# A change to a kernel

A Trainium2 kernel in raw Bass. Each change is traced through the code before it is run; then its result is given, and at the end why.

## The inputs

From the reference program:

~~~python
kernel_name = 'mk_xattn_ffn_d2_seqx_r4_1cfae7'
~~~

The reference program's inputs, by name, type and shape:

~~~text
x: float32 [4, 512, 512]
ctx_1024: float32 [4, 512, 256]
L0_xattn_Wq: float32 [128, 256]
L0_xattn_bq: float32 [128]
L0_xattn_Wk: float32 [128, 256]
L0_xattn_bk: float32 [128]
L0_ffn_w_router: float32 [512]
L0_ffn_wq: float32 [512, 2048]
L0_ffn_bq: float32 [2048]
L0_ffn_wk: float32 [512, 1024]
L0_ffn_bk: float32 [1024]
L0_ffn_wv: float32 [512, 1024]
L0_ffn_bv: float32 [1024]
L0_ffn_wo: float32 [2048, 512]
L0_ffn_w_gate: float32 [512, 2048]
L0_ffn_w_up: float32 [512, 2048]
L0_ffn_w_down: float32 [2048, 512]
L0_ffn_ln1_w: float32 [512]
L0_ffn_ln2_w: float32 [512]
L1_xattn_Wq: float32 [512, 512]
L1_xattn_bq: float32 [512]
L1_xattn_Wk: float32 [256, 512]
L1_xattn_bk: float32 [512]
L1_xattn_Wv: float32 [256, 512]
L1_xattn_bv: float32 [512]
L1_xattn_Wkv_dca: float32 [256, 1024]
L1_xattn_bkv_dca: float32 [1024]
L1_xattn_qn_w: float32 [32]
L1_xattn_qn_b: float32 [32]
L1_xattn_kn_w: float32 [32]
L1_xattn_kn_b: float32 [32]
L1_xattn_kn_dca_w: float32 [32]
L1_xattn_kn_dca_b: float32 [32]
L1_xattn_Wo: float32 [512, 512]
L1_xattn_bo: float32 [512]
L1_ffn_gate_w: float32 [512, 32]
L1_ffn_w_gate: float32 [32, 512, 352]
L1_ffn_w_up: float32 [32, 512, 352]
L1_ffn_w_down: float32 [32, 352, 512]
L1_ffn_sw_gate: float32 [512, 704]
L1_ffn_sw_up: float32 [512, 704]
L1_ffn_sw_down: float32 [704, 512]
~~~

## The kernel

This version passes the check below. Parts that the changes do not touch are left out, as marked.

~~~python
import math
from contextlib import ExitStack
import numpy as np
import concourse.bass as bass
from concourse import mybir
F32 = mybir.dt.float32
F32R = mybir.dt.float32r
I32 = mybir.dt.int32
U32 = mybir.dt.uint32
ALU = mybir.AluOpType
ACT = mybir.ActivationFunctionType
AX = mybir.AxisListType
P = 128
B, S, D = 4, 512, 512
TOK = B * S
NT = TOK // P
JT = S // P
CC = D // P
CTX = 256
KC = CTX // P
class Core:
# ... lines 22 to 27 stand in the diff
    return made
def end_stage(nc, c):
    with nc.Block() as block:
        @block.gpsimd
        def _(pool):
            nc.clear_and_free_semaphores(c.of_stage)
    c.of_stage = []
class Chain:
    def __init__(self, eng, sem, base=0):
        self.eng, self.sem, self.n, self.base = eng, sem, 0, base
# ... lines 38 to 44 left out
def load_constants(nc, c):
    with ExitStack() as stack:
        ctx_rows = sbuf(nc, stack, "ctx_rows", [P, 2, JT, CTX])
        const_loaded, ctx_even, ctx_odd, turned, copied = sems(
            nc, c, "c_", "const_loaded ctx_even ctx_odd turned copied")
        ctx_loaded = [ctx_even, ctx_odd]
        block = stack.enter_context(nc.Block())
# ... lines 52 to 72 left out
        def _(act):
            for b in range(B):
                act.wait_ge(turned, b + 1)
                for k in range(KC):
                    last = nc.scalar.copy(c.ctxT[:, b, k, :], c.bank[2 * (b % 2) + k][:])
                last.then_inc(copied, 1)
def map_attention(nc, c):
    with ExitStack() as stack:
# ... lines 81 to 94 left out
        w_loaded, w_turned, w_copied = sems(nc, c, "a_", "w_loaded w_turned w_copied")
        x_loaded = sems(nc, c, "a_", " ".join(f"x_loaded{b}" for b in range(B)))
        var_ready, rstd_ready, xln_ready, xln_turned, xlnT_ready = sems(
            nc, c, "a_", "var_ready rstd_ready xln_ready xln_turned xlnT_ready")
        qk_ready, qkT_ready, energy_ready, max_ready, exp_ready, prob_ready = sems(
            nc, c, "a_", "qk_ready qkT_ready energy_ready max_ready exp_ready prob_ready")
        prob_turned, attT_ready, mixed, added, dve_chain = sems(
            nc, c, "a_", "prob_turned attT_ready mixed added dve_chain")
        block = stack.enter_context(nc.Block())
# ... lines 104 to 165 left out
        def _(act):
# ... lines 167 to 176 left out
            def copy_att(b):
                act.wait_ge(prob_turned, b + 1)
                for k in range(CC):
                    last = nc.scalar.copy(attT[:, b % 2, k, :], c.bank[ATT_T[k]][:])
                last.then_inc(attT_ready, 1)
            def copy_xln(b):
                act.wait_ge(xln_turned, b + 1)
                for k in range(CC):
                    last = nc.scalar.copy(xlnT[:, k, :], c.bank[XLN_T[k]][:])
                last.then_inc(xlnT_ready, 1)
            act.wait_ge(w_turned, 1)
            for s in range(2):
                last = nc.scalar.copy(wT[:, s], c.bank[s][:, 0:CTX].rearrange("p (k d) -> p k d", k=KC))
# ... lines 190 to 271 left out
        last = nc.vector.bn_aggr(mv[:, t, :], c.stats[:, t, :])
# ... lines 273 to 275 left out
def token_choice_ffn(nc, c):
    CAP = S // 8
    GROUPS = B * CAP // P
    DH = 128
    HALF = DH // 2
    KVH = 8
    QH = 2
    HEAD_COLS = (QH + 2) * DH
    SLOTS = GROUPS * P
    INNER = 2048
    with ExitStack() as kept:
        slot_hot_T = sbuf(nc, kept, "b_slot_hot_T", [P, NT, P])
        picked = sbuf(nc, kept, "b_picked", [P, GROUPS, D])
        x1 = sbuf(nc, kept, "b_x1", [P, GROUPS, D])
        angle = sbuf(nc, kept, "b_angle", [P, GROUPS, 3, HALF])
        gate = sbuf(nc, kept, "b_gate", [P, GROUPS])
        hT = sbuf(nc, kept, "b_hT", [P, CC, SLOTS])
        ln_w = sbuf(nc, kept, "b_ln_w", [P, 2, CC])
# ... lines 294 to 299 stand in the diff
            rstd = sbuf(nc, stack, "b_rstd", [P, NT])
            w_router = sbuf(nc, stack, "b_w_router", [P, D])
            score = sbuf(nc, stack, "b_score", [P, NT])
            shift = sbuf(nc, stack, "b_shift", [P, NT])
            of_batch = sbuf(nc, stack, "b_of_batch", [B, S])
            left = sbuf(nc, stack, "b_left", [B, S])
            best = sbuf(nc, stack, "b_best", [B, CAP // 8, 8])
            picks = sbuf(nc, stack, "b_picks", [B, S])
            ones = sbuf(nc, stack, "b_ones", [B, S])
# ... lines 309 to 314 left out
            router_loaded, loaded, var_ready, rstd_ready, shift_ready, row_ready, score_ready, scores_turned, ones_set = sems(
                nc, c, "b_", "router_loaded loaded var_ready rstd_ready shift_ready row_ready score_ready scores_turned ones_set")
            slots_found, slots_turned, hot_ready, gathered, hot_turned, chain_dve, gate_ready, gate_exp = sems(
                nc, c, "b_", "slots_found slots_turned hot_ready gathered hot_turned chain_dve gate_ready gate_exp")
            block = stack.enter_context(nc.Block())
            @block.sync
            def _(sp):
                sp.dma_start(w_router[:], c.dram["L0_ffn_w_router"].partition_broadcast(P)).then_inc(router_loaded, 16)
                for dst, src in ((slot_base[:], c.dram["i_slot_base"]), (iota[:], c.dram["i_count"]),
# ... lines 324 to 326 left out
                    sp.dma_start(dst, src, allow_slow_non_contiguous=True).then_inc(loaded, 16)
                for k in range(CC):
                    rows = slice(k * P, (k + 1) * P)
                    for src, at, cols in ((c.dram["L0_ffn_wq"], 0, QH * DH), (c.dram["L0_ffn_wk"], QH * DH, DH),
                                          (c.dram["L0_ffn_wv"], (QH + 1) * DH, DH)):
                        sp.dma_start(w_heads[:, k, :, at:at + cols],
                                     src[rows, :].rearrange("p (h n) -> p h n", n=cols)).then_inc(heads_loaded, 16)
# ... lines 334 to 339 left out
            def _(dve):
# ... lines 341 to 370 left out
                for g in range(GROUPS):
                    last = nc.vector.tensor_copy(gate[:, g:g + 1], c.bank[2 + g][:, DH:DH + 1])
                last.then_inc(gate_ready, 1)
                for g in range(GROUPS):
                    nc.vector.tensor_copy(picked[:, g, :], c.bank[g][:])
                    nc.vector.tensor_copy(x1[:, g, :], c.bank[g][:])
# ... lines 377 to 379 left out
                chain.link(nc.vector.tensor_scalar(gate[:], gate[:], 1.0, None, ALU.add))
                nc.vector.reciprocal(gate[:], gate[:])
            @block.scalar
            def _(act):
# ... lines 384 to 389 left out
                nc.scalar.activation(gate[:], gate[:], ACT.Exp, scale=-1.0).then_inc(gate_exp, 1)
                act.wait_ge(hot_turned, 1)
                for q in range(4):
                    nc.scalar.copy(slot_hot_T[:, 4 * q:4 * q + 4, :], c.bank[4 + q][:].rearrange("p (t s) -> p t s", t=4))
# ... lines 394 to 422 left out
        def rms_turned(stack, pre, row, sq, which):
            ms = sbuf(nc, stack, pre + "ms", [P, GROUPS])
            squared, ms_ready, r_ready, row_ready, turned, hT_ready, chained = sems(
                nc, c, pre, "squared ms_ready r_ready row_ready turned hT_ready chained")
            def on_act(act):
                for g in range(GROUPS):
                    nc.scalar.activation(sq[:, g, :], row[:, g, :], ACT.Square, accum_out=ms[:, g:g + 1]).then_inc(squared, 1)
                act.wait_ge(turned, 1)
                for k in range(CC):
                    last = nc.scalar.mul(hT[:, k, :], c.bank[k // 2][:, (k % 2) * SLOTS:(k % 2 + 1) * SLOTS], ln_w[:, which, k:k + 1])
                last.then_inc(hT_ready, 1)
            def on_dve(dve):
                dve.wait_ge(squared, GROUPS)
                nc.vector.tensor_scalar(ms[:], ms[:], 1.0 / D, 1e-6, ALU.mult, ALU.add).then_inc(ms_ready, 1)
                dve.wait_ge(r_ready, 1)
                for g in range(GROUPS):
                    last = nc.vector.tensor_scalar(sq[:, g, :], row[:, g, :], ms[:, g:g + 1], None, ALU.mult)
                last.then_inc(row_ready, 1)
            def on_pool(pool):
                pool.wait_ge(ms_ready, 1)
                nc.gpsimd.tensor_tensor(ms[:], ms[:], c.minus_half[:, 0:GROUPS], ALU.pow).then_inc(r_ready, 1)
            def on_pe(pe):
                pe.wait_ge(row_ready, 1)
                for k in range(CC):
                    for g in range(GROUPS):
                        last = nc.tensor.transpose(c.bank[k // 2][:, (k % 2) * SLOTS + g * P:(k % 2) * SLOTS + (g + 1) * P],
# ... lines 449 to 455 stand in the diff
            causal = sbuf(nc, stack, "b_causal", [P, GROUPS * SLOTS])
            qkv = sbuf(nc, stack, "b_qkv", [P, 2, GROUPS, HEAD_COLS])
            turn = sbuf(nc, stack, "b_turn", [P, GROUPS, QH + 1, DH])
            qk = sbuf(nc, stack, "b_qk", [P, GROUPS, QH + 1, DH])
            qT = sbuf(nc, stack, "b_qT", [P, QH, SLOTS])
            kT = sbuf(nc, stack, "b_kT", [P, SLOTS])
            prob = sbuf(nc, stack, "b_prob", [P, QH, GROUPS * SLOTS])
            probT = sbuf(nc, stack, "b_probT", [P, GROUPS, QH * SLOTS])
            oT = sbuf(nc, stack, "b_oT", [P, QH * SLOTS])
            nmax = sbuf(nc, stack, "b_nmax", [P, QH * GROUPS])
            rsum = sbuf(nc, stack, "b_rsum", [P, QH * GROUPS])
            wo_even, wo_odd, bias_loaded, projected, biased_ready, qk_ready, qk_turned, qkT_ready = sems(
                nc, c, "b_", "wo_even wo_odd bias_loaded projected biased_ready qk_ready qk_turned qkT_ready")
            scored, max_ready, exp_ready, prob_ready, prob_turned, probT_ready, valued, oT_ready, out_ready, added = sems(
                nc, c, "b_", "scored max_ready exp_ready prob_ready prob_turned probT_ready valued oT_ready out_ready added")
# ... lines 471 to 477 stand in the diff
                for src, at, cols in ((c.dram["L0_ffn_bq"], 0, QH * DH), (c.dram["L0_ffn_bk"], QH * DH, DH),
                                      (c.dram["L0_ffn_bv"], (QH + 1) * DH, DH)):
                    sp.dma_start(bias[:, :, at:at + cols],
                                 src.partition_broadcast(P).rearrange("p (h n) -> p h n", n=cols)).then_inc(bias_loaded, 16)
                sp.dma_start(causal[:], c.dram["i_causal"]).then_inc(bias_loaded, 16)
                for h in range(KVH):
                    if h >= 2:
# ... lines 485 to 490 stand in the diff
            @block.vector
            def _(dve):
                rms_dve(dve)
                dve.wait_ge(bias_loaded, 4 * 16)
                def rotate(h, par):
                    dve.wait_ge(projected, h + 1)
                    for g in range(GROUPS):
                        last = nc.vector.tensor_tensor(qkv[:, par, g, :].unsqueeze(1), c.bank[g][:].unsqueeze(1),
                                                       bias[:, bass.ds(h, 1), :], ALU.add)
                    last.then_inc(biased_ready, 1)
                    dve.wait_ge(biased_ready, h + 1)
                    rows = qkv[:, par, :, 0:(QH + 1) * DH]
                    cos = angle[:, :, 0:1, :].broadcast_to((P, GROUPS, 2 * (QH + 1), HALF))
                    nc.vector.tensor_tensor(qk[:].rearrange("p g h (a d) -> p g (h a) d", a=2),
                                            rows.rearrange("p g (n d) -> p g n d", d=HALF), cos, ALU.mult)
                    for half, which in ((0, 2), (1, 1)):
                        other = rows.rearrange("p g (h a d) -> p g h a d", a=2, d=HALF)[:, :, :, 1 - half, :]
# ... lines 508 to 512 left out
                def add_out(h):
                    dve.wait_ge(out_ready, h + 1)
                    for g in range(GROUPS):
                        last = nc.vector.tensor_tensor(x1[:, g, :], x1[:, g, :], c.bank[6 + g][:], ALU.add)
                    last.then_inc(added, 1)
                def a_head(h, par, first=False, last_head=False):
# ... lines 519 to 529 left out
                    nc.vector.tensor_tensor(flat, flat, rsum[:].unsqueeze(2).broadcast_to((P, QH * GROUPS, SLOTS)),
# ... lines 531 to 538 left out
                with dve.Fori(1, KVH // 2 - 1) as n:
# ... lines 540 to 545 left out
            def _(act):
                rms_act(act)
                with act.Fori(0, KVH) as h:
                    act.wait_ge(qk_turned, h + 1)
                    nc.scalar.copy(qT[:].rearrange("p q s -> p (q s)"), c.bank[2][:])
                    nc.scalar.copy(kT[:], c.bank[3][:, 0:SLOTS]).then_inc(qkT_ready, 1)
                    act.wait_ge(max_ready, h + 1)
                    for n in range(QH * GROUPS):
                        q, g = divmod(n, GROUPS)
                        part = prob[:, q, g * SLOTS:(g + 1) * SLOTS]
                        last = nc.scalar.activation(part, part, ACT.Exp, bias=nmax[:, n:n + 1], accum_out=rsum[:, n:n + 1])
                    last.then_inc(exp_ready, 1)
                    act.wait_ge(prob_turned, h + 1)
                    for n in range(GROUPS):
                        last = nc.scalar.copy(probT[:, n, :], c.bank[4 + n][:])
                    last.then_inc(probT_ready, 1)
                    act.wait_ge(valued, h + 1)
                    nc.scalar.copy(oT[:], c.bank[2][:]).then_inc(oT_ready, 1)
            @block.tensor
            def _(pe):
                rms_pe(pe)
                pe.wait_ge(heads_loaded, 3 * CC * 16)
                def project(h, first=False):
                    if not first:
                        pe.wait_ge(biased_ready, h)
                    for g in range(GROUPS):
                        for k in range(CC):
                            last = nc.tensor.matmul(c.bank[g][:], hT[:, k, g * P:(g + 1) * P], w_heads[:, k, bass.ds(h, 1), :],
                                                    start=(k == 0), stop=(k == CC - 1))
                    last.then_inc(projected, 1)
                def out(h, par, loads, first=False):
# ... lines 577 to 580 left out
                    for g in range(GROUPS):
                        for q in range(QH):
                            last = nc.tensor.matmul(c.bank[6 + g][:], oT[:, q * SLOTS + g * P:q * SLOTS + (g + 1) * P],
                                                    w_o[:, par, q, :], start=(q == 0), stop=(q == QH - 1))
                    last.then_inc(out_ready, 1)
                def a_head(h, par, loads=1, first=False, second=False, last_head=False):
# ... lines 587 to 589 left out
                    for g in range(GROUPS):
                        for q in range(QH):
                            nc.tensor.transpose(c.bank[2][:, q * SLOTS + g * P:q * SLOTS + (g + 1) * P], qk[:, g, q, :], c.ident[:])
# ... lines 593 to 595 left out
                    for q in range(QH):
                        for g in range(GROUPS):
                            last = nc.tensor.matmul(c.bank[4 + q][:, g * SLOTS:(g + 1) * SLOTS], qT[:, q, g * P:(g + 1) * P],
# ... lines 599 to 605 left out
                    for q in range(QH):
                        for g in range(GROUPS):
                            for n in range(GROUPS):
                                last = nc.tensor.transpose(c.bank[4 + n][:, q * SLOTS + g * P:q * SLOTS + (g + 1) * P],
                                                           prob[:, q, g * SLOTS + n * P:g * SLOTS + (n + 1) * P], c.ident[:])
                    last.then_inc(prob_turned, 1)
                    pe.wait_ge(probT_ready, h + 1)
                    for n in range(GROUPS):
                        last = nc.tensor.matmul(c.bank[2][:], qkv[:, par, n, (QH + 1) * DH:(QH + 2) * DH], probT[:, n, :],
                                                start=(n == 0), stop=(n == GROUPS - 1))
                    last.then_inc(valued, 1)
                project(0, first=True)
                a_head(0, 0, first=True)
                a_head(1, 1, second=True)
                with pe.Fori(1, KVH // 2 - 1) as n:
                    a_head(n * 2, 0, n)
                    a_head(n * 2 + 1, 1, n + 1)
                a_head(KVH - 2, 0, KVH // 2 - 1)
                a_head(KVH - 1, 1, KVH // 2, last_head=True)
# ... lines 625 to 665 stand in the diff
                chain.link(nc.vector.tensor_tensor(x1[:], x1[:], picked[:], ALU.subtract))
                for g in range(GROUPS):
                    last = nc.vector.tensor_scalar(x1[:, g, :], x1[:, g, :], gate[:, g:g + 1], None, ALU.mult)
                last.then_inc(diff_ready, 1)
                for t in range(NT):
                    dve.wait_ge(spread, t + 1)
                    nc.vector.tensor_tensor(c.X[:, t, :], c.X[:, t, :], c.bank[t % 8][:], ALU.add).then_inc(landed, 1)
                    if t > 0:
                        row_stats(nc, dve, c, t - 1, landed, t)
# ... lines 675 to 724 stand in the diff
                        pe.wait_ge(landed, t - 7)
                    nc.tensor.matmul(c.bank[t % 8][:], slot_hot_T[:, t, :], x1[:, t // (NT // GROUPS), :],
                                     start=True, stop=True).then_inc(spread, 1)
X_H = 16
X_HD = D // X_H
X_LAST = 16
def project_heads(nc, c):
    H, HD, LAST = X_H, X_HD, X_LAST
    MAIN = S - LAST
    SCALE = HD ** -0.5
    with ExitStack() as stack:
# ... lines 736 to 746 left out
        rows = sbuf(nc, stack, "x_rows", [P, JT, D])
# ... lines 748 to 756 left out
        q_loaded, loaded, kv_loaded, affine_loaded, var_ready, rstd_ready, rows_ready, rows_turned, rowsT_ready, ctx_ready = sems(
            nc, c, "x_", "q_loaded loaded kv_loaded affine_loaded var_ready rstd_ready rows_ready rows_turned rowsT_ready ctx_ready")
        q_weights_ready, kv_weights_ready, q_done, kv_done, q_copied, k_copied, hvar_ready, hrstd_ready, squared, dve_chain = sems(
            nc, c, "x_", "q_weights_ready kv_weights_ready q_done kv_done q_copied k_copied hvar_ready hrstd_ready squared dve_chain")
        q_scaled, k_scaled, zeroed, stored_even, stored_odd = sems(
            nc, c, "x_", "q_scaled k_scaled zeroed stored_even stored_odd")
        stored = [stored_even, stored_odd]
        block = stack.enter_context(nc.Block())
# ... lines 765 to 769 left out
        def _(sp):
            end = slice(P - LAST, P)
# ... lines 772 to 774 left out
            for dst, src in (
# ... lines 776 to 779 left out
                sp.dma_start(dst, src).then_inc(loaded, 16)
# ... lines 781 to 787 left out
            for n, at, rows_, name in ((0, 0, slice(0, P), "qn_w"), (0, 1, slice(0, P), "qn_b"),
                                       (1, 0, slice(0, P), "kn_w"), (1, 1, slice(0, P), "kn_b"),
                                       (2, 0, slice(0, P - LAST), "kn_w"), (2, 1, slice(0, P - LAST), "kn_b"),
                                       (2, 0, end, "kn_dca_w"), (2, 1, end, "kn_dca_b")):
                sp.dma_start(affine[rows_, n, at, :], c.dram["L1_xattn_" + name].partition_broadcast(
# ... lines 793 to 800 left out
        def _(pool):
# ... lines 802 to 805 left out
            with pool.Fori(0, B) as b:
# ... lines 807 to 811 left out
        def _(dve):
            chain = Chain(dve, dve_chain)
            norm_rows_into(nc, dve, chain, c, mv, rstd, var_ready, rstd_ready, 1e-5)
            def write_rows(b):
                for j in range(JT):
                    t = b * JT + j
                    last = nc.vector.tensor_scalar(rows[:, j, :], c.X[:, t, :], mv[:, t, 0:1], rstd[:, t:t + 1],
                                                   ALU.subtract, ALU.mult)
# ... lines 820 to 824 left out
            def finish(b, a, tile, scaled):
# ... lines 826 to 828 left out
                for at, op in enumerate((ALU.mult, ALU.add)):
                    if a == 0:
                        last = nc.vector.tensor_tensor(heads, heads, affine[:, 0, at, :].unsqueeze(1).broadcast_to((P, JT * H, HD)), op)
                    else:
                        most = tile[:, 0:JT - 1, :].rearrange("p j (h d) -> p (j h) d", d=HD)
                        nc.vector.tensor_tensor(most, most, affine[:, 1, at, :].unsqueeze(1).broadcast_to((P, (JT - 1) * H, HD)), op)
                        end = by_head(tile[:, JT - 1, :])
                        last = nc.vector.tensor_tensor(end, end, affine[:, 2, at, :].unsqueeze(1).broadcast_to((P, H, HD)), op)
                    if at == 0:
# ... lines 838 to 884 left out
        def _(act):
            for b in range(B):
# ... lines 887 to 890 left out
                nc.scalar.copy(ctx_last[:, :, P - LAST:P], c.ctxT[:, b, :, MAIN:S]).then_inc(ctx_ready, 1)
# ... lines 892 to 938 left out
E_ = 32
TOPK = 6
EG = 4
EPG = E_ // EG
M = 352
# ... lines 944 to 950 left out
def hold_routing(nc, c, stack):
# ... lines 952 to 957 left out
    c.w_gate = sbuf(nc, stack, "f_w_gate", [P, CC, E_])
    c.iota = sbuf(nc, stack, "f_iota", [P, E_])
    c.part = sbuf(nc, stack, "f_part", [P, 1])
# ... lines 961 to 963 left out
    at = 0
# ... lines 965 to 987 left out
class Choice:
# ... lines 989 to 993 left out
        self.hot, self.member, self.rows = c.hot[:, :, of, :], c.member[:, of, :], c.hs[:, of, :]
# ... lines 995 to 1010 left out
    def find_top(self):
        nc, link = self.nc, self.link
        kept = self.best.unsqueeze(3).broadcast_to((P, self.n, EG, EPG))
# ... lines 1014 to 1031 left out
    def mark_hot(self):
        shape = (P, self.n, E_)
# ... lines 1034 to 1041 left out
def context_attention(nc, c):
    H, HD, LAST = X_H, X_HD, X_LAST
# ... lines 1044 to 1046 left out
    GROUPS = B * GPB
    LAST_P = P - LAST
    PAIRS = 2 * JT
    KINDS = ("q", "k")
    with ExitStack() as stack:
# ... lines 1052 to 1066 left out
        high = [sbuf(nc, stack, f"y_{a}_high", [P, 3, S], F32R) for a in KINDS]
        low = [sbuf(nc, stack, f"y_{a}_low", [P, 3, S], F32R) for a in KINDS]
# ... lines 1069 to 1074 left out
        const_loaded, w_loaded, zeros_set, zeros_stored, sel_ready, blank_set = sems(
            nc, c, "y_", "const_loaded w_loaded zeros_set zeros_stored sel_ready blank_set")
        rows_even, rows_odd, v_even, v_odd = sems(nc, c, "y_", "rows_even rows_odd v_even v_odd")
        q_turned, k_turned, q_high, k_high, q_exact, k_exact, q_low, k_low = sems(
            nc, c, "y_", "q_turned k_turned q_high k_high q_exact k_exact q_low k_low")
        scored, max_ready, nmax_turned, nmaxT_ready, shifted, exp_ready, added_two, added_three = sems(
            nc, c, "y_", "scored max_ready nmax_turned nmaxT_ready shifted exp_ready added_two added_three")
        summed, sums_ready, inverted, scales_ready, main_valued, last_valued, main_scaled, last_scaled = sems(
            nc, c, "y_", "summed sums_ready inverted scales_ready main_valued last_valued main_scaled last_scaled")
        mixed, out_ready, added = sems(nc, c, "y_", "mixed out_ready added")
        stats_ready, var_ready, rstd_ready, rows_ready, rows_turned, rowsT_ready, gated, logitsT_ready, logits_turned, exped = sems(
            nc, c, "y_", "stats_ready var_ready rstd_ready rows_ready rows_turned rowsT_ready gated logitsT_ready logits_turned exped")
        choice_loaded, set_loaded, choice_chain, weighed = sems(nc, c, "y_", "choice_loaded set_loaded choice_chain weighed")
# ... lines 1088 to 1097 left out
        def _(sp):
# ... lines 1099 to 1101 left out
            def load_rows(g):
                for kind, name in enumerate(("d_xq", "d_xk")):
                    sp.dma_start(row[kind][:, g % 2], of_group(name, g)).then_inc(rows_loaded[g % 2], 16)
# ... lines 1105 to 1120 left out
            sp.dma_start(c.w_gate[:], c.dram["L1_ffn_gate_w"].rearrange("(k p) n -> p k n", p=P)).then_inc(choice_loaded, 16)
            for dst, src in ((c.iota[:], c.dram["i_iota"][:, 0:E_]), (c.part[:], c.dram["i_part"]),
                             (c.earlier[:], c.dram["i_earlier"]), (c.steps_of[:], c.dram["i_steps"])):
                sp.dma_start(dst, src).then_inc(choice_loaded, 16)
            sp.wait_ge(zeros_set, 1)
            for g in range(GROUPS):
                if g + 2 < GROUPS:
                    for kind in range(2):
                        sp.wait_ge(turned[kind], g + 1)
# ... lines 1130 to 1137 left out
            for kind in range(2):
                sp.wait_ge(turned[kind], GROUPS)
                sp.wait_ge(low_ready[kind], GROUPS)
# ... lines 1141 to 1149 left out
        def _(pool):
            nc.gpsimd.memset(v_last[:], 0.0).then_inc(blank_set, 1)
            nc.gpsimd.memset(zeros[:], 0.0).then_inc(zeros_set, 1)
            def low_part(g, kind):
                pool.wait_ge(exact_ready[kind], g + 1)
                pool.wait_ge(high_ready[kind], g + 1)
                if g >= 3:
                    pool.wait_ge(shifted, (g - 2) * JT)
                nc.gpsimd.tensor_tensor(low[kind][:, g % 3, :], exact[kind][:], high[kind][:, g % 3, :].bitcast(F32),
                                        ALU.subtract).then_inc(low_ready[kind], 1)
# ... lines 1160 to 1168 left out
            def mix(g):
                pool.wait_ge(main_scaled, g + 1)
                pool.wait_ge(last_scaled, g + 1)
                if g // GPB >= 2:
                    pool.wait_ge(out_ready, (g // GPB - 1) * JT)
# ... lines 1174 to 1198 left out
        def _(dve):
# ... lines 1200 to 1226 left out
            def add_out(t):
                dve.wait_ge(out_ready, t + 1)
# ... lines 1229 to 1239 left out
            def norm_row(t):
# ... lines 1241 to 1249 left out
                nc.vector.tensor_scalar(c.hs[:, t, 0:D], c.X[:, t, :], c.mv[:, t, 0:1], c.rstd[:, t:t + 1],
                                        ALU.subtract, ALU.mult).then_inc(rows_ready, 1)
# ... lines 1252 to 1302 left out
        def _(act):
            def split(g, kind):
                act.wait_ge(turned[kind], g + 1)
                if g >= 3:
                    act.wait_ge(shifted, (g - 2) * JT)
                nc.scalar.copy(high[kind][:, g % 3, :], FIRST).then_inc(high_ready[kind], 1)
                if g >= 1:
                    act.wait_ge(low_ready[kind], g)
                nc.scalar.copy(exact[kind][:], FIRST).then_inc(exact_ready[kind], 1)
            def copy_nmaxT(g):
                act.wait_ge(nmax_turned, g + 1)
                nc.scalar.copy(nmaxT[:], FIRST).then_inc(nmaxT_ready, 1)
# ... lines 1315 to 1334 left out
            def copy_rowsT(b):
# ... lines 1336 to 1338 left out
                if b >= 2:
                    act.wait_ge(gated, 1)
                for k in range(CC):
                    act.wait_ge(rows_turned, b * CC + k + 1)
                    nc.scalar.copy(rowsT[HELD[b]][k], c.bank[k]).then_inc(rowsT_ready, 1)
            def turn_of(n, of):
                act.wait_ge(gated, n + 1)
                nc.scalar.copy(c.logitsT[of, :], LOGITS_T[of, :]).then_inc(logitsT_ready, 1)
# ... lines 1347 to 1359 left out
        def _(pe):
            def turn_rows(g, kind):
# ... lines 1362 to 1364 left out
                last.then_inc(turned[kind], 1)
            def scores(g, n):
# ... lines 1367 to 1372 left out
                for h in (h0, h0 + 1):
                    at = slice(h * HD, (h + 1) * HD)
# ... lines 1375 to 1382 left out
            def shifted_scores(g, n):
# ... lines 1384 to 1390 left out
                for part in range(4):
                    for h in range(HPG):
                        at = slice(h * HD, (h + 1) * HD)
# ... lines 1394 to 1431 left out
            def project(t):
# ... lines 1433 to 1439 left out
                last.then_inc(out_ready, 1)
            pe.wait_ge(sel_ready, 1)
            for g in range(2):
                for kind in range(2):
                    if g > 0 or kind > 0:
                        pe.wait_ge(exact_ready[1 - kind], g + kind)
# ... lines 1446 to 1457 left out
            def gate(batches):
# ... lines 1459 to 1463 left out
                last.then_inc(gated, 1)
# ... lines 1465 to 1543 left out
def routed_ffn(nc, c):
    ME = 3
# ... lines 1546 to 1549 left out
    with ExitStack() as stack:
        hs, gu_in, d_in, iota, part, steps_of = c.hs, c.gu_in, c.d_in, c.iota, c.part, c.steps_of
# ... lines 1552 to 1559 left out
        picked = [sbuf(nc, stack, f"e_picked{n}", [P, TOPK]) for n in range(2)]
# ... lines 1561 to 1564 left out
        mid = [sbuf(nc, stack, f"e_mid{n}", [P, M]) for n in range(2)]
        midT_high = sbuf(nc, stack, "e_midT_high", [P, ME, P], F32R)
        midT_low = sbuf(nc, stack, "e_midT_low", [P, ME, P], F32R)
# ... lines 1568 to 1579 left out
        members_ready, counted, expert_ready, expert_turned, dve_chain, slots_ready, table_ready, ones_set, tri_loaded = sems(
            nc, c, "r_", "members_ready counted expert_ready expert_turned dve_chain slots_ready table_ready ones_set tri_loaded")
        weights_ready, counts_taken, choice_ready = sems(nc, c, "r_", "weights_ready counts_taken choice_ready")
        scattered = sems(nc, c, "e_", " ".join(f"scattered{n}" for n in range(SCATTERS)))
        gathered = sems(nc, c, "e_", " ".join(f"gathered{n}" for n in range(GATHERS)))
        row_even, row_odd, y_even, y_odd, weight_taken, x_stored, set_high = sems(
            nc, c, "e_", "row_even row_odd y_even y_odd weight_taken x_stored set_high")
        row_loaded, y_stored = [row_even, row_odd], [y_even, y_odd]
        gate_loaded, up_loaded, down_loaded, arrivals_seen, high_ready, gate_split, up_split, down_split = sems(
            nc, c, "e_", "gate_loaded up_loaded down_loaded arrivals_seen high_ready gate_split up_split down_split")
        row_turned, rowT_high_ready, rowT_low_ready, gate_done, up_done, silu_ready, mid_ready, mid_turned = sems(
            nc, c, "e_", "row_turned rowT_high_ready rowT_low_ready gate_done up_done silu_ready mid_ready mid_turned")
        midT_high_ready, midT_low_ready, down_done, y_copied = sems(
# ... lines 1593 to 1601 left out
        def _(sp):
            def load(n, gate, up, down):
                sp.wait_ge(gate_split, n)
                sp.dma_start(gu_in[:, :, 0:M], gate.rearrange("(k p) n -> p k n", p=P)).then_inc(gate_loaded, 16)
                sp.wait_ge(up_split, n)
                sp.dma_start(gu_in[:, :, M:2 * M], up.rearrange("(k p) n -> p k n", p=P)).then_inc(up_loaded, 16)
                sp.wait_ge(down_split, n)
                sp.dma_start(d_in[:, 0:2, :], down[0:2 * P, :].rearrange("(k p) n -> p k n", p=P)).then_inc(down_loaded, 16)
                sp.dma_start(d_in[0:LAST_M, 2, :], down[2 * P:M, :]).then_inc(down_loaded, 16)
# ... lines 1611 to 1631 left out
        def _(pool):
            def arrived(sem, n):
                pool.wait_ge(sem, n)
                pool.nop().then_inc(arrivals_seen, 1)
            def split_down(par, highs):
# ... lines 1637 to 1640 left out
                nc.gpsimd.tensor_tensor(d_low[0:LAST_M, par, 2, :], d_in[0:LAST_M, 2, :],
                                        d_high[0:LAST_M, par, 2, :].bitcast(F32), ALU.subtract).then_inc(down_split, 1)
            def split(n, par, place, done=None):
# ... lines 1644 to 1650 left out
                nc.gpsimd.tensor_tensor(gu_low[:, par, :, 0:M], gu_in[:, :, 0:M], gu_high[:, par, :, 0:M].bitcast(F32),
                                        ALU.subtract).then_inc(gate_split, 1)
                pool.wait_ge(high_ready, 3 * place + 1)
                nc.gpsimd.tensor_tensor(gu_low[:, par, :, M:2 * M], gu_in[:, :, M:2 * M],
                                        gu_high[:, par, :, M:2 * M].bitcast(F32), ALU.subtract).then_inc(up_split, 1)
# ... lines 1656 to 1663 left out
            nc.gpsimd.tensor_tensor(gu_low[:, 0, :, M:2 * M], gu_in[:, :, M:2 * M],
                                    gu_high[:, 0, :, M:2 * M].bitcast(F32), ALU.subtract).then_inc(up_split, 1)
# ... lines 1666 to 1692 left out
        def pieces(par):
# ... lines 1694 to 1698 left out
        def _(act):
# ... lines 1700 to 1702 left out
            def silus(i, par):
                act.wait_ge(gate_done, i + 1)
                nc.scalar.activation(silu[par][:], G[par][:, 0:M], ACT.Silu).then_inc(silu_ready, 1)
            def copy_rowT(i, par):
                act.wait_ge(row_turned, i + 1)
                nc.scalar.copy(rowT_high[par][:], XT.rearrange("p (k n) -> p k n", k=CC)).then_inc(rowT_high_ready, 1)
            def copy_midT(i):
                act.wait_ge(mid_turned, i + 1)
                nc.scalar.copy(midT_high[:, 0:2, :], HT[:, 0:2 * P].rearrange("p (k n) -> p k n", k=2))
                nc.scalar.copy(midT_high[0:LAST_M, 2, :], HT[0:LAST_M, 2 * P:3 * P]).then_inc(midT_high_ready, 1)
# ... lines 1713 to 1733 left out
            nc.scalar.copy(gu_high[:, 0, :, 0:M], gu_in[:, :, 0:M]).then_inc(set_high, 1)
# ... lines 1735 to 1751 left out
        def _(dve):
            chain = Chain(dve, dve_chain)
            link = chain.link
            def low_rowT(i, par):
                dve.wait_ge(rowT_high_ready, i + 1)
                nc.vector.tensor_tensor(rowT_low[par][:], XT.rearrange("p (k n) -> p k n", k=CC),
                                        rowT_high[par][:].bitcast(F32), ALU.subtract).then_inc(rowT_low_ready, 1)
# ... lines 1759 to 1762 left out
            def low_midT(i):
                dve.wait_ge(midT_high_ready, i + 1)
                nc.vector.tensor_tensor(midT_low[:, 0:2, :], HT[:, 0:2 * P].rearrange("p (k n) -> p k n", k=2),
                                        midT_high[:, 0:2, :].bitcast(F32), ALU.subtract)
                nc.vector.tensor_tensor(midT_low[0:LAST_M, 2, :], HT[0:LAST_M, 2 * P:3 * P],
                                        midT_high[0:LAST_M, 2, :].bitcast(F32), ALU.subtract).then_inc(midT_low_ready, 1)
            def multiply(i, par, taken=None):
                dve.wait_ge(silu_ready, i + 1)
                dve.wait_ge(up_done, i + 1)
                if taken is None:
                    nc.vector.tensor_tensor(mid[par][:], silu[par][:], U[par][:, 0:M], ALU.mult).then_inc(mid_ready, 1)
                else:
                    dve.wait_ge(weight_taken, taken)
                    nc.vector.scalar_tensor_tensor(mid[par][:], silu[par][:], row_weight[par][:], U[par][:, 0:M],
                                                   ALU.mult, ALU.mult).then_inc(mid_ready, 1)
# ... lines 1778 to 1816 left out
            def lay_out_tiles():
# ... lines 1818 to 1821 left out
                for h in range(2):
                    of = slice(h * E_ // 2, (h + 1) * E_ // 2)
                    shape = (P, E_ // 2, NT)
# ... lines 1825 to 1848 left out
            nc.vector.tensor_tensor(gu_low[:, 0, :, 0:M], gu_in[:, :, 0:M], gu_high[:, 0, :, 0:M].bitcast(F32),
                                    ALU.subtract).then_inc(gate_split, 1)
# ... lines 1851 to 1895 left out
            for i in (TILES - 1, TILES - 2):
                dve.wait_ge(y_stored[i % 2], 16 * ((i - SHARED_TILES) // 2 + 1))
                dve.nop().then_inc(y_copied, 1)
        @block.tensor
        def _(pe):
# ... lines 1901 to 1919 left out
            def turn_mid(i, par):
                pe.wait_ge(mid_ready, i + 1)
                for k in range(ME):
                    n = cuts[k + 1] - cuts[k]
                    last = nc.tensor.transpose(HT[0:n, k * P:(k + 1) * P], mid[par][:, cuts[k]:cuts[k + 1]], c.ident[:])
                last.then_inc(mid_turned, 1)
            def product(bank, par, buffer, at, low_parts=None):
                for k in range(CC):
                    for n, w in enumerate((gu_high, gu_low)):
                        nc.tensor.matmul(bank[:, 0:M].unsqueeze(1), rowT_high[par][:, k, :],
                                         w[:, bass.ds(buffer, 1), k, at:at + M], start=(k == 0 and n == 0), stop=False)
                if low_parts is not None:
                    pe.wait_ge(rowT_low_ready, low_parts)
                for k in range(CC):
                    last = nc.tensor.matmul(bank[:, 0:M].unsqueeze(1), rowT_low[par][:, k, :],
                                            gu_high[:, bass.ds(buffer, 1), k, at:at + M],
                                            start=False, stop=(k == CC - 1))
                return last
            def down(i, par, e, before=None):
                buffer = e % 2
                pe.wait_ge(midT_high_ready, i + 1)
                pe.wait_ge(down_split, e + 1)
                if before is not None:
                    pe.wait_ge(y_copied, before)
                for k in range(ME):
                    n = cuts[k + 1] - cuts[k]
                    for m, w in enumerate((d_high, d_low)):
                        nc.tensor.matmul(Y[par].unsqueeze(1), midT_high[0:n, k, :], w[0:n, bass.ds(buffer, 1), k, :],
                                         start=(k == 0 and m == 0), stop=False)
                pe.wait_ge(midT_low_ready, i + 1)
                for k in range(ME):
                    n = cuts[k + 1] - cuts[k]
                    last = nc.tensor.matmul(Y[par].unsqueeze(1), midT_low[0:n, k, :], d_high[0:n, bass.ds(buffer, 1), k, :],
                                            start=False, stop=(k == ME - 1))
                last.then_inc(down_done, 1)
            def set_of(i):
                return pe.value_load(tile_set[0:1, bass.ds(i - SHARED_TILES, 1)], min_val=2, max_val=E_ + 1)
            def tile(i, par, e, old, more=True, loads=None, used=None, before=None, also=None):
# ... lines 1958 to 1962 left out
                product(G[par], par, buffer, 0, i + 1).then_inc(gate_done, 1)
# ... lines 1964 to 1968 left out
                product(U[par], par, buffer, M).then_inc(up_done, 1)
# ... lines 1970 to 1998 left out
def build(nc, aps, out):
    c = Core()
    c.dram = aps
    c.out = out
    c.of_stage = []
    with ExitStack() as stack:
# ... lines 2005 to 2009 left out
        c.bank = [c.psum[:, n, :] for n in range(8)]
        half_set, = sems(nc, c, "g_", "half_set")
# ... lines 2012 to 2066 left out
~~~

## The check

Each version is built for the chip and then run in the instruction-level simulator with its race detector on. The run must end, and the outputs must be finite and agree with the reference within bounds. A version can fail by a data race, a semaphore race, a deadlock, NaN or inf, wrong values, a read of memory that it has not written, or a refusal by the build. The simulator fills memory that was never written with NaN and refuses most reads of bytes that still belong to an earlier tile. The race detector takes semaphore waits and drains, with what follows from them, as order. Queue order serves between TensorE's matmuls and transposes, except in the row-tile case below; on another engine it does not order a compute instruction's write after an earlier compute instruction's read, whatever the distance. It also counts as data races, when nothing orders them, two engines on one PSUM bank and 32-partition quadrant, reads included; two matmuls from different row tiles of one tiling mode into one bank and quadrant; and two Pool instructions in which different Q7 cores both read or both write the same 16 partitions, the cores being counted from each operand's start partition. A wait on an engine's compute instruction covers its earlier compute instructions. Most reads of SBUF or PSUM bytes last written under another tensor's name are refused, padding included.

## Change 1, to the kernel above

~~~diff
--- before.py
+++ after.py
@@ -22,6 +22,8 @@
     pass
 def sbuf(nc, stack, name, shape, dt=F32):
     return stack.enter_context(nc.sbuf_tensor(name, shape, dt))
+def far_sbuf(nc, stack, name, shape, dt=F32):
+    return stack.enter_context(nc.sbuf_tensor(name, shape, dt, side="right"))
 def sems(nc, c, prefix, names):
     made = [nc.alloc_semaphore(prefix + n) for n in names.split()]
     c.of_stage += made
@@ -294,6 +296,20 @@
         heads_held = kept.enter_context(ExitStack())
         w_heads = sbuf(nc, heads_held, "b_w_heads", [P, CC, KVH, HEAD_COLS])
         heads_loaded, = sems(nc, c, "b_", "heads_loaded")
+        PARTS = INNER // 512
+        PIECES = [("gate", 0), ("up", 0)]
+        for n in range(1, PARTS):
+            PIECES += [("gate", n), ("up", n), ("down", n - 1)]
+        PIECES += [("down", PARTS - 1)]
+        RAW, RING, EARLY = 4, 4, 2
+        raw = [far_sbuf(nc, kept, f"b_raw{n}", [P, 4, 512]) for n in range(EARLY)]
+        raw_loaded = sems(nc, c, "b_", " ".join(f"raw{n}_loaded" for n in range(RAW)))
+        def load_piece(sp, p):
+            kind, n = PIECES[p]
+            cols = slice(n * 512, (n + 1) * 512)
+            src = c.dram["L0_ffn_w_" + kind]
+            src = src[cols, :] if kind == "down" else src[:, cols]
+            sp.dma_start(raw[p % RAW][:], src.rearrange("(k p) n -> p k n", p=P)).then_inc(raw_loaded[p % RAW], 16)
         with ExitStack() as stack:
             hs = sbuf(nc, stack, "b_hs", [P, NT, D])
             mv = sbuf(nc, stack, "b_mv", [P, NT, 2])
@@ -449,7 +465,7 @@
                                                    sq[:, g, k * P:(k + 1) * P], c.ident[:])
                 last.then_inc(turned, 1)
                 pe.wait_ge(hT_ready, 1)
-            return on_act, on_dve, on_pool, on_pe
+            return on_act, on_dve, on_pool, on_pe, hT_ready
         with ExitStack() as stack:
             w_o = sbuf(nc, stack, "b_w_o", [P, 2, QH, D])
             bias = sbuf(nc, stack, "b_bias", [P, KVH, HEAD_COLS])
@@ -471,7 +487,7 @@
             wo_loaded = [wo_even, wo_odd]
             turn_ready, masked, inverted = sems(nc, c, "b_", "turn_ready masked inverted")
             block = stack.enter_context(nc.Block())
-            rms_act, rms_dve, rms_pool, rms_pe = rms_turned(stack, "b_r1_", picked, qkv[:, 0], 0)
+            rms_act, rms_dve, rms_pool, rms_pe, _ = rms_turned(stack, "b_r1_", picked, qkv[:, 0], 0)
             SCALE = DH ** -0.5
             @block.sync
             def _(sp):
@@ -485,6 +501,9 @@
                         sp.wait_ge(out_ready, h - 1)
                     sp.dma_start(w_o[:, h % 2], c.dram["L0_ffn_wo"][h * QH * DH:(h + 1) * QH * DH, :].rearrange(
                         "(q d) n -> d q n", d=DH)).then_inc(wo_loaded[h % 2], 16)
+                    if h == 2:
+                        for p in range(EARLY):
+                            load_piece(sp, p)
             @block.gpsimd
             def _(pool):
                 rms_pool(pool)
@@ -625,41 +644,66 @@
                 out(KVH - 1, 1, KVH // 2)
         heads_held.close()
         with ExitStack() as stack:
-            PARTS = INNER // 512
-            w_gate = sbuf(nc, stack, "b_w_gate", [P, CC, INNER])
-            w_up = sbuf(nc, stack, "b_w_up", [P, CC, INNER])
-            w_down = sbuf(nc, stack, "b_w_down", [P, INNER // P, D])
+            raw += [sbuf(nc, stack, f"b_raw{n}", [P, 4, 512]) for n in range(EARLY, RAW)]
+            high, low = [[sbuf(nc, stack, f"b_w_{part}{n}", [P, 4, 512], F32R) for n in range(RING)] for part in ("high", "low")]
             act_g = sbuf(nc, stack, "b_act_g", [P, GROUPS, 512])
             mid = sbuf(nc, stack, "b_mid", [P, GROUPS, 512])
-            midT = sbuf(nc, stack, "b_midT", [P, GROUPS, 512])
-            part_loaded = sems(nc, c, "b_", " ".join(f"part{n}_loaded" for n in range(PARTS)))
+            midT_high, midT_low = [sbuf(nc, stack, f"b_midT_{part}", [P, GROUPS, 512], F32R) for part in ("high", "low")]
+            hT_high, hT_low = [sbuf(nc, stack, f"b_hT_{part}", [P, CC, SLOTS], F32R) for part in ("high", "low")]
             gated, upped, silu_ready, mid_ready, mid_turned, midT_ready, out_ready = sems(
                 nc, c, "b_", "gated upped silu_ready mid_ready mid_turned midT_ready mlp_ready")
             chain_dve, diff_ready, spread, landed = sems(nc, c, "b_", "chain3 diff_ready spread landed")
+            piece_high, piece_low, hT_high_ready, hT_low_ready, midT_low_ready = sems(
+                nc, c, "b_", "piece_high piece_low hT_high_ready hT_low_ready midT_low_ready")
             block = stack.enter_context(nc.Block())
-            rms_act, rms_dve, rms_pool, rms_pe = rms_turned(stack, "b_r2_", x1, mid, 1)
+            rms_act, rms_dve, rms_pool, rms_pe, hT_written = rms_turned(stack, "b_r2_", x1, mid, 1)
             @block.sync
             def _(sp):
-                for n in range(PARTS):
-                    cols = slice(n * 512, (n + 1) * 512)
-                    for dst, src in ((w_gate, c.dram["L0_ffn_w_gate"]), (w_up, c.dram["L0_ffn_w_up"])):
-                        sp.dma_start(dst[:, :, cols], src.rearrange("(k p) n -> p k n", p=P)[:, :, cols]).then_inc(part_loaded[n], 16)
-                    sp.dma_start(w_down[:, n * 4:(n + 1) * 4, :], c.dram["L0_ffn_w_down"].rearrange("(k p) n -> p k n", p=P)[
-                        :, n * 4:(n + 1) * 4, :]).then_inc(part_loaded[n], 16)
+                for p in range(EARLY, len(PIECES)):
+                    if p >= RAW:
+                        sp.wait_ge(piece_low, p - RAW + 1)
+                    load_piece(sp, p)
             @block.gpsimd
             def _(pool):
                 rms_pool(pool)
             @block.vector
             def _(dve):
-                rms_dve(dve)
-                with dve.Fori(0, PARTS) as n:
+                def low_of(*pieces):
+                    for p in pieces:
+                        dve.wait_ge(piece_high, p + 1)
+                        nc.vector.tensor_tensor(low[p % RING][:], raw[p % RAW][:], high[p % RING][:].bitcast(F32), ALU.subtract).then_inc(piece_low, 1)
+                def multiply(n):
                     dve.wait_ge(silu_ready, n + 1)
                     dve.wait_ge(upped, n + 1)
                     for g in range(GROUPS):
                         last = nc.vector.tensor_tensor(mid[:, g, :], act_g[:, g, :], c.bank[2 + g][:], ALU.mult)
                     last.then_inc(mid_ready, 1)
+                def low_midT(n):
+                    dve.wait_ge(midT_ready, n + 1)
+                    for g in range(GROUPS):
+                        last = nc.vector.tensor_tensor(midT_low[:, g, :], c.bank[4 + g][:], midT_high[:, g, :].bitcast(F32), ALU.subtract)
+                    last.then_inc(midT_low_ready, 1)
+                low_of(0, 1)
+                rms_dve(dve)
+                dve.wait_ge(hT_high_ready, 1)
+                nc.vector.tensor_tensor(hT_low[:], hT[:], hT_high[:].bitcast(F32), ALU.subtract).then_inc(hT_low_ready, 1)
+                low_of(2, 3)
+                multiply(0)
+                low_of(4)
+                low_midT(0)
+                low_of(5)
+                multiply(1)
+                low_of(6, 7)
+                low_midT(1)
+                low_of(8)
+                multiply(2)
+                low_of(9, 10)
+                low_midT(2)
+                low_of(11)
+                multiply(3)
+                low_midT(3)
                 chain = Chain(dve, chain_dve)
-                dve.wait_ge(out_ready, 1)
+                dve.wait_ge(out_ready, PARTS)
                 for g in range(GROUPS):
                     last = nc.vector.tensor_tensor(x1[:, g, :], x1[:, g, :], c.bank[6 + g][:], ALU.add)
                 chain.link(last)
@@ -675,50 +719,92 @@
                 row_stats(nc, dve, c, NT - 1, landed, NT)
             @block.scalar
             def _(act):
-                rms_act(act)
-                with act.Fori(0, PARTS) as n:
+                def high_of(*pieces):
+                    for p in pieces:
+                        act.wait_ge(raw_loaded[p % RAW], 16 * (p // RAW + 1))
+                        if p >= RING:
+                            kind, n = PIECES[p - RING]
+                            act.wait_ge({"gate": gated, "up": upped, "down": out_ready}[kind], n + 1)
+                        nc.scalar.copy(high[p % RING][:], raw[p % RAW][:]).then_inc(piece_high, 1)
+                def silus(n):
                     act.wait_ge(gated, n + 1)
                     for g in range(GROUPS):
                         last = nc.scalar.activation(act_g[:, g, :], c.bank[g][:], ACT.Silu)
                     last.then_inc(silu_ready, 1)
+                def copy_midT(n):
                     act.wait_ge(mid_turned, n + 1)
                     for g in range(GROUPS):
-                        last = nc.scalar.copy(midT[:, g, :], c.bank[4 + g][:])
+                        last = nc.scalar.copy(midT_high[:, g, :], c.bank[4 + g][:])
                     last.then_inc(midT_ready, 1)
+                high_of(0, 1)
+                rms_act(act)
+                act.wait_ge(hT_written, 1)
+                nc.scalar.copy(hT_high[:], hT[:]).then_inc(hT_high_ready, 1)
+                high_of(2, 3)
+                silus(0)
+                high_of(4)
+                copy_midT(0)
+                silus(1)
+                high_of(5, 6, 7)
+                copy_midT(1)
+                silus(2)
+                high_of(8, 9, 10)
+                copy_midT(2)
+                silus(3)
+                high_of(11)
+                copy_midT(3)
             @block.tensor
             def _(pe):
                 rms_pe(pe)
-                def product(at, w, n):
+                pe.wait_ge(hT_high_ready, 1)
+                def product(at, p):
+                    pe.wait_ge(piece_low, p + 1)
                     for g in range(GROUPS):
+                        rows = slice(g * P, (g + 1) * P)
                         for k in range(CC):
-                            last = nc.tensor.matmul(c.bank[at + g][:], hT[:, k, g * P:(g + 1) * P],
-                                                    w[:, k, n * 512:(n + 1) * 512], start=(k == 0), stop=(k == CC - 1))
+                            for m, w in enumerate((high, low)):
+                                nc.tensor.matmul(c.bank[at + g][:], hT_high[:, k, rows], w[p % RING][:, k, :], start=(k == 0 and m == 0), stop=False)
+                    pe.wait_ge(hT_low_ready, 1)
+                    for g in range(GROUPS):
+                        rows = slice(g * P, (g + 1) * P)
+                        for k in range(CC):
+                            last = nc.tensor.matmul(c.bank[at + g][:], hT_low[:, k, rows], high[p % RING][:, k, :], start=False, stop=(k == CC - 1))
                     return last
                 def turn_mid(n):
                     pe.wait_ge(mid_ready, n + 1)
+                    if n >= 1:
+                        pe.wait_ge(midT_low_ready, n)
                     for g in range(GROUPS):
                         for k in range(4):
                             last = nc.tensor.transpose(c.bank[4 + g][:, k * P:(k + 1) * P], mid[:, g, k * P:(k + 1) * P], c.ident[:])
                     last.then_inc(mid_turned, 1)
-                def down(n):
+                def down(n, p):
                     pe.wait_ge(midT_ready, n + 1)
+                    pe.wait_ge(piece_low, p + 1)
                     for g in range(GROUPS):
                         for k in range(4):
-                            last = nc.tensor.matmul(c.bank[6 + g][:], midT[:, g, k * P:(k + 1) * P], w_down[:, n * 4 + k, :],
-                                                    start=(n == 0 and k == 0), stop=(n == PARTS - 1 and k == 3))
+                            for m, w in enumerate((high, low)):
+                                nc.tensor.matmul(c.bank[6 + g][:], midT_high[:, g, k * P:(k + 1) * P], w[p % RING][:, k, :],
+                                                 start=(n == 0 and k == 0 and m == 0), stop=False)
+                    pe.wait_ge(midT_low_ready, n + 1)
+                    for g in range(GROUPS):
+                        for k in range(4):
+                            last = nc.tensor.matmul(c.bank[6 + g][:], midT_low[:, g, k * P:(k + 1) * P], high[p % RING][:, k, :],
+                                                    start=False, stop=(n == PARTS - 1 and k == 3))
                     return last
-                for n in range(PARTS):
-                    pe.wait_ge(part_loaded[n], 3 * 16)
-                    if n >= 1:
-                        pe.wait_ge(silu_ready, n)
-                    product(0, w_gate, n).then_inc(gated, 1)
-                    if n >= 1:
-                        turn_mid(n - 1)
-                    product(2, w_up, n).then_inc(upped, 1)
-                    if n >= 1:
-                        down(n - 1)
-                turn_mid(PARTS - 1)
-                down(PARTS - 1).then_inc(out_ready, 1)
+                for p, (kind, n) in enumerate(PIECES):
+                    if kind == "gate":
+                        if n >= 1:
+                            pe.wait_ge(silu_ready, n)
+                        product(0, p).then_inc(gated, 1)
+                    elif kind == "up":
+                        if n >= 1:
+                            turn_mid(n - 1)
+                        product(2, p).then_inc(upped, 1)
+                    else:
+                        if n == PARTS - 1:
+                            turn_mid(n)
+                        down(n, p).then_inc(out_ready, 1)
                 pe.wait_ge(diff_ready, 1)
                 for t in range(NT):
                     if t >= 8:
~~~

### Trace

1. Hunks in order.
   - `far_sbuf` is a new allocator call with `side="right"`.
   - Kept scope: `PIECES`, `RAW=4`, `RING=4`, `EARLY=2`, two far `raw` tensors, four `raw{n}_loaded` semaphores, `load_piece`.
   - `rms_turned` returns `hT_ready` as a fifth value; both callers unpack five.
   - Attention sync queue: pieces 0 and 1 are loaded at `h == 2`.
   - FFN block: whole weights give way to `raw` 2-3 and F32R rings `high`/`low`. `midT` and `hT` are split in two. `piece_high`, `piece_low`, `hT_high_ready`, `hT_low_ready`, `midT_low_ready` are new, and `part_loaded` goes.
   - Vector, scalar and tensor programs are rewritten. `out_ready` now counts to `PARTS` = 4.

2. Piece numbering. The loop gives 0 gate0, 1 up0, 2 gate1, 3 up1, 4 down0, 5 gate2, 6 up2, 7 down1, 8 gate3, 9 up3, 10 down2, 11 down3. Vector low calls cover 0,1 / 2,3 / 4 / 5 / 6,7 / 8 / 9,10 / 11, and scalar high calls cover the same twelve ascending. Counts `p + 1` therefore name the right piece.

3. Early loads. Do the early DMAs hit live bytes? They write only `b_raw0` and `b_raw1`, held by `kept` through both blocks. The first reader is `high_of(0, 1)`, behind `act.wait_ge(raw_loaded[p % RAW], 16 * (p // RAW + 1))`. The Trainium skill's DMA page says only the full 16 means all data landed; 16 is awaited. `raw +=` extends the list that `load_piece` reads, so pieces 2 and 3 find their tensors.

4. Raw reuse. Piece 4 writes `raw[0]` after `piece_low >= 1`; piece 11 writes `raw[3]` after `piece_low >= 8`, i.e. piece 7. The low subtraction itself waited `piece_high`, so both readers are finished. Can two loads fill one semaphore together? The second load on a slot follows the wait on the first through `piece_high` and `piece_low`, so 16, 32, 48 are unambiguous.

5. Ring reuse. `high_of(4)` waits `gated >= 1`; 5 waits `upped >= 1`; 6 `gated >= 2`; 7 `upped >= 2`; 8 `out_ready >= 1`; 9 `gated >= 3`; 10 `upped >= 3`; 11 `out_ready >= 2`. Each is the last matmul of piece p-4, the low-stationary part included. The vector read of old `high` is covered because the tensor engine had waited `piece_low`. `low[p % 4]` is rewritten after `piece_high >= p+1`, which inherits the same wait.

6. RMS and hT. `rms_pe` turns into banks 0 and 1 and waits `hT_ready`, so gate0 may write them. Scalar waits `hT_written` on its own last `mul` before copying `hT`. Vector waits `hT_high_ready`; every product waits `hT_low_ready` before using `hT_low`. `mid` serves as `sq`: `multiply(0)` writes it after `upped >= 1`, behind the transposes that read it.

7. Banks 0-3, `act_g` and `mid`. Gate n waits `silu_ready >= n`. Up n is preceded by `turn_mid(n - 1)`, which waits `mid_ready >= n`, so banks 2 and 3 are free. Does `silus(1)` overwrite `act_g` under `multiply(0)`? `copy_midT(0)` stands before it and waits `mid_turned >= 1`, hence `mid_ready >= 1`. The same holds for 2 and 3. `multiply(n)` waits `upped >= n+1`, after the transposes of the old `mid`.

8. Banks 4 and 5 now have two readers. Scalar copies, then vector subtracts after `midT_ready`, so the two do not meet in a bank. `turn_mid(n)` for n >= 1 waits `midT_low_ready >= n`. Rewriting `midT_high` in `copy_midT(1)` needs `mid_turned >= 2`, at piece 6, after down0 at piece 4. For n=3, `turn_mid(3)` at piece 11 follows down2 at piece 10. `midT_low` inherits this through `midT_ready`.

9. Banks 6 and 7. Start is set only at n=0, k=0, m=0 for each g; the two groups use separate banks. Stop falls on n=3, k=3 of the low part. The skill's rule for an accumulation chain is first matmul flagged, rest not; it is kept. Products high·high, high·low and low·high are all present, so the rounding loss is only of low·low size plus the rounding of the low parts.

10. Deadlock, first trip. Scalar: high 0,1, rms, hT_high, high 2,3, `silus(0)` on gated 1. Gate0 needs `piece_low` 1 and `hT_low_ready`, both before vector's `low_of(2, 3)`. Vector `multiply(0)` needs silu 1 and upped 1 (`piece_low` 2). Mid: `low_of(5)` needs high 5, which follows `silus(1)`, on gated 2 (`piece_low` 3). High 7 needs upped 2, which needs `turn_mid(0)` and `piece_low` 4, both earlier. `copy_midT(1)` needs piece 6's turn: `mid_ready` 2, down0 with `piece_low` 5, gate2 with `piece_low` 6. All are earlier.

11. Deadlock, last trips. High 8 needs down0. High 10 needs upped 3, which needs `piece_low` 7. `copy_midT(2)` needs down1 (`piece_low` 8, `midT_low_ready` 2) and gate3 (`piece_low` 9); vector issues `low_of(8)` before `multiply(2)`. High 11 needs `out_ready` 2. Up3 needs `piece_low` 10, down2 `piece_low` 11, down3 `piece_low` 12 and `midT_low_ready` 4. Vector reaches each without a cycle, then waits `out_ready >= 4`.

12. Tail. `diff_ready` follows `multiply(3)`, `low_midT(3)` and the bank 6/7 reads on vector, and `multiply(3)` waited silu 4. Spread matmuls may reuse all eight banks.

13. Legality. Subtractions into F32R with `.bitcast(F32)` and F32R matmuls match forms printed in `routed_ffn`. `low_midT` has one PSUM input. Scalar copies write SBUF. Moving width is 512.

14. Space in attention, in bytes. Kept: 8192+4096+4096+1536+8+4096+32 = 22056. `w_heads` 65536. `raw` 16384. Attention tensors: 8192+16384+2048+8192+3072+3072+2048+1024+4096+4096+2048+40 = 54312. Sum 158288. `c.X` 32768 and `c.ctxT` 16384 by their indexing give 207440; `ident` adds 512, and stats a few hundred. The usable space is about 212992, leaving roughly 4.6 KB for undisplayed constants. It fits by what is printed.

15. Space in the routing block. The same base of 22056+65536+16384+49152 plus about 1 KB, and 43584 of printed tensors, leaves near 15 KB for lines 309-314. Those lines are left out, so the total cannot be formed. The FFN block is smaller: about 141 KiB plus the globals.

16. Weighing. No race, cycle or wrong index was found. The riskiest new access is the second reader of banks 4 and 5, closed by `pe.wait_ge(midT_low_ready, n)`; ring reuse is closed by the `gated`/`upped`/`out_ready` wait in `high_of`. What remains is an allocation refusal from the 16 KiB held early, which the visible lines do not establish. The forecast is a pass.

Verdict before the run: it passes the check (chance of passing: 80 in 100).

### Result

The version passed the check. It also gave the right result on a Trainium2 chip.

## Why change 1 passed

A near version read memory that it had not written, or went out of bounds:

~~~text
RuntimeError: Attempt to read data for sbuf tensor b_hT_high (id: 81) accessed memory that's potentially conflicting with
  - b_qkv (line 24, 
~~~

From that version to this one:

~~~diff
--- before.py
+++ after.py
@@ -654,6 +654,6 @@
                 nc, c, "b_", "gated upped silu_ready mid_ready mid_turned midT_ready mlp_ready")
             chain_dve, diff_ready, spread, landed = sems(nc, c, "b_", "chain3 diff_ready spread landed")
-            piece_high, piece_low, piece_used, hT_high_ready, hT_low_ready, midT_low_ready = sems(
-                nc, c, "b_", "piece_high piece_low piece_used hT_high_ready hT_low_ready midT_low_ready")
+            piece_high, piece_low, hT_high_ready, hT_low_ready, midT_low_ready = sems(
+                nc, c, "b_", "piece_high piece_low hT_high_ready hT_low_ready midT_low_ready")
             block = stack.enter_context(nc.Block())
             rms_act, rms_dve, rms_pool, rms_pe, hT_written = rms_turned(stack, "b_r2_", x1, mid, 1)
@@ -724,5 +724,6 @@
                         act.wait_ge(raw_loaded[p % RAW], 16 * (p // RAW + 1))
                         if p >= RING:
-                            act.wait_ge(piece_used, p - RING + 1)
+                            kind, n = PIECES[p - RING]
+                            act.wait_ge({"gate": gated, "up": upped, "down": out_ready}[kind], n + 1)
                         nc.scalar.copy(high[p % RING][:], raw[p % RAW][:]).then_inc(piece_high, 1)
                 def silus(n):
@@ -756,4 +757,5 @@
             def _(pe):
                 rms_pe(pe)
+                pe.wait_ge(hT_high_ready, 1)
                 def product(at, p):
                     pe.wait_ge(piece_low, p + 1)
@@ -804,5 +806,4 @@
                             turn_mid(n)
                         down(n, p).then_inc(out_ready, 1)
-                    pe.nop().then_inc(piece_used, 1)
                 pe.wait_ge(diff_ready, 1)
                 for t in range(NT):
~~~

The place most easily broken is the first read of `hT_high` on the tensor engine. Scalar writes it with `nc.scalar.copy(hT_high[:], hT[:]).then_inc(hT_high_ready, 1)`. `rms_pe` ends at `pe.wait_ge(hT_ready, 1)`, which covers only the write of `hT`. `product(0, 0)` then waits for `piece_low` 1, which vector reaches in `low_of(0, 1)`, before the RMS work. Its `pe.wait_ge(hT_low_ready, 1)` stands behind the `hT_high` matmuls. Only `pe.wait_ge(hT_high_ready, 1)` after `rms_pe(pe)` orders the copy before the first read.

The near version lacks that line. Its message names a read of `b_hT_high` in conflict with `b_qkv`, an attention tensor whose space had been released: the bytes had not yet been written under the new name. The message names no instruction; the first gate matmul is the likely reader. The deciding rule, refusal of bytes last written under another tensor's name, comes from the stated check and the message. The missing order follows from the code.

Ring reuse also holds: `high_of` waits on `gated`, `upped` or `out_ready`, each incremented by the last matmul of piece p-4. The Trainium skill's PSUM page says that engine-attached updates fire on completion.

The trace in hindsight. The forecast was right. Step 6 came nearest to the deciding place but listed only the `hT_ready` wait in `rms_pe`, scalar's `hT_written` wait, vector's `hT_high_ready` wait and the `hT_low_ready` wait. It never named the tensor engine's own `pe.wait_ge(hT_high_ready, 1)`, so the first read of `hT_high` stayed unclosed. Step 5 rightly closed ring reuse, and steps 10 and 11 the cycles. Steps 14 and 15 left space open over undisplayed tensors; the pass settles that doubt.

To carry over. When an operand is split into a derived copy made by another engine, check that each consumer waits for the copy before its first read. A wait for the original, or one placed after that read, does not cover it.
